# A change to a kernel

A Trainium2 kernel in raw Bass. Each change is traced through the code before it is run; then its result is given, and at the end why.

## The inputs

The reference program's inputs, by name, type and shape:

~~~text
x: float32 [32, 128, 128]
ctx_1024: float32 [32, 128, 128]
L0_attn_Wq: float32 [128, 1024]
L0_attn_Wk: float32 [128, 1024]
L0_attn_Wv: float32 [128, 1024]
L0_attn_Wo: float32 [1024, 128]
L0_attn_betas: float32 [1, 16, 1, 64]
L0_xattn_Wq: float32 [128, 128]
L0_xattn_Wk: float32 [128, 128]
L0_xattn_Wv: float32 [128, 128]
L0_ffn_Wg: float32 [128, 8]
L0_ffn_bg: float32 [8]
L0_ffn_W1: float32 [8, 128, 512]
L0_ffn_b1: float32 [8, 512]
L0_ffn_W2: float32 [8, 512, 128]
L0_ffn_b2: float32 [8, 128]
~~~

## The kernel

This version passes the check below. Parts that the changes do not touch are left out, as marked.

~~~python
from contextlib import ExitStack
import numpy as np
import concourse.bass as bass
from concourse import mybir
F32 = mybir.dt.float32
F32R = mybir.dt.float32r
U32 = mybir.dt.uint32
ALU = mybir.AluOpType
ACT = mybir.ActivationFunctionType
X = mybir.AxisListType.X
P = 128
B = 32
D = 128
H = 16
SEG = 2
L = 64
DK = 64
C = 16
J = L // H
HF = C * DK
# ... lines 21 to 29 left out
def shape_constants():
    ident = np.eye(P, dtype=np.float32)
    tok = np.arange(P)
    head, seg = (tok % L) // J, tok // L
# ... lines 34 to 36 left out
    half = D // 2
    scale_vec = (np.arange(0, D, 2, dtype=np.float32) + np.float32(0.4 * D)) / np.float32(1.4 * D)
    pos = np.arange(P, dtype=np.float32)
    scale = scale_vec[None, :] ** (pos / np.float32(512.0))[:, None]
# ... lines 41 to 44 left out
    for s in (scale, np.float32(1.0) / scale):
# ... lines 46 to 68 left out
NCONST = _at
def run_steps(eng, step, n, peeled=1):
# ... lines 71 to 79 left out
def is_step(t, *values):
    return isinstance(t, int) and t in values
# ... lines 82 to 84 left out
def norm_dve(dve, stats, n, ready, sq_ready):
    mean, var, rstd, tmp = (n[k][:, :] for k in ("mean", "var", "rstd", "tmp"))
    def col(c):
        return stats[:, :, c:c + 1].rearrange("p b o -> p (b o)")
    dve.tensor_tensor(mean, col(1), col(4), ALU.add)
    dve.tensor_tensor(tmp, col(1), col(4), ALU.subtract)
    dve.tensor_tensor(var, col(2), col(5), ALU.add).then_inc(ready, 1)
    dve.wait_ge(ready, 1)
    dve.tensor_scalar(mean, mean, 0.5, None, ALU.mult)
    dve.tensor_scalar(var, var, 1.0 / D, EPS, ALU.mult, ALU.add)
    dve.scalar_tensor_tensor(rstd, tmp, 0.25, tmp, ALU.mult, ALU.mult).then_inc(ready, 1)
    dve.wait_ge(ready, 2)
    dve.tensor_tensor(var, var, rstd, ALU.add).then_inc(ready, 1)
# ... lines 98 to 100 left out
    dve.tensor_tensor(tmp, rstd, rstd, ALU.mult).then_inc(ready, 1)
    dve.wait_ge(ready, 5)
    dve.tensor_tensor(tmp, tmp, var, ALU.mult).then_inc(ready, 1)
    dve.wait_ge(ready, 6)
    dve.tensor_scalar(tmp, tmp, -0.5, 1.5, ALU.mult, ALU.add).then_inc(ready, 1)
# ... lines 106 to 112 stand in the diff
        def sem(name):
            return ctx.enter_context(nc.semaphore(name))
        def cst(name):
            return const[:, CONST_AT[name][0]:CONST_AT[name][1]]
        w_k, w_q, w_v = (ctx.enter_context(nc.sbuf_tensor(n, [P, 2, HF], F32R)) for n in ("w_k", "w_q", "w_v"))
        w_o = sb("w_o", [P, C // 2, D])
# ... lines 119 to 128 stand in the diff
        zg_all = sb("zg_all", [P, H, 2, DK])
        qT = sb("qT", [DK, P, C])
        kT = sb("kT", [DK, P, C])
        s_max = sb("s_max", [P, H])
        s_exp = sb("s_exp", [P, H, L])
        row_sum = sb("row_sum", [P, H])
        row_rec = sb("row_rec", [P, H])
        sq_sum = sb("sq_sum", [P, H])
        sq_rec = sb("sq_rec", [P, H])
        ps = sb("ps", [P, H, 2 * DK])
        psT = sb("psT", [P, H, P])
        pos_qv = [sb(f"pos_qv{i}", [P, H, 2 * DK]) for i in range(2)]
        lhs = sb("lhs", [P, SEG, H, DK])
        attT = sb("attT", [P, C // 2, P])
# ... lines 143 to 150 left out
        beta_loaded = sem("beta_loaded")
        xt_ready, xt_evac, xt_low, w_split = sem("xt_ready"), sem("xt_evac"), sem("xt_low"), sem("w_split")
        tanh_ready, gate_ready = sem("tanh_ready"), sem("gate_ready")
        x_pad, x_staged = sem("x_pad"), sem("x_staged")
        k_proj, q_proj, v_proj = sem("k_proj"), sem("q_proj"), sem("v_proj")
        k_evac, q_evac, v_evac = sem("k_evac"), sem("q_evac"), sem("v_evac")
        exp_cut, sk_ready, sq_ready, k_summed = sem("exp_cut"), sem("sk_ready"), sem("sq_ready"), sem("k_summed")
# ... lines 158 to 164 stand in the diff
        row_summed, row_inv, p_ready = sem("row_summed"), sem("row_inv"), sem("p_ready")
        sq_summed, sq_inv, sqn_ready = sem("sq_summed"), sem("sq_inv"), sem("sqn_ready")
        ps_turned, psT_evac = sem("ps_turned"), sem("psT_evac")
        mem_ready, mem_evac = sem("mem_ready"), sem("mem_evac")
        att_ready, att_evac = sem("att_ready"), sem("att_evac")
# ... lines 170 to 172 left out
        def _(sp):
            ident = slice(*CONST_AT["ident"])
            rest = slice(CONST_AT["ident"][1], NCONST)
            sp.dma_start(const[:, ident], consts[:, ident]).then_inc(ident_loaded, 16)
            for i in range(XL):
                b = slice(i * B // XL, (i + 1) * B // XL)
                sp.dma_start(r_all[:, b, :], x[b].rearrange("b p d -> p b d")).then_inc(x_loaded[i], 16)
            for dst, w, ready in zip(raw, (Wk, Wq, Wv), (wk_loaded, wq_loaded, wv_loaded)):
# ... lines 181 to 190 stand in the diff
                sp.wait_ge(stored_qv, 16 * (t + 1))
                for n in range(SEG):
# ... lines 193 to 200 stand in the diff
                sp.dma_start(zg_all[L:, :, :, :], scratch_z[bass.ds(t, 1)].to_broadcast([L, H, 2, DK])).then_inc(z_loaded, 16)
            run_steps(sp, step, B)
        @block.gpsimd
# ... lines 204 to 210 stand in the diff
                pool.tensor_copy(x_cur[p][:, :, :], xT[:, bass.ds(t, 1), :, :].rearrange("p o a c -> p (o a) c")).then_inc(x_staged, 1)
            pool.memset(xT[:, B:B + 1, :, :].bitcast(F32), 0.0).then_inc(x_pad, 1)
            pool.wait_ge(x_pad, 1)
            pool.wait_ge(xt_low, B // 4)
            stage_x(0, 0)
            def step(half, p, one, two):
                t = 2 * half + p
                if one:
                    stage_x(t + 1, 1 - p)
                if two:
                    q = 1 - p
                    u = t - 1
                    pool.wait_ge(sq_inv, t)
                    if not is_step(u, 0):
# ... lines 225 to 240 stand in the diff
                            pool.wait_ge(ps_turned, 4 * t)
                        s = slice(8 * hh, 8 * hh + 8)
                        pool.tensor_tensor(ps[:, s, 0:DK], s_exp[:, s, :],
                                           row_rec[:, s].unsqueeze(2).to_broadcast([P, 8, L]), ALU.mult).then_inc(p_ready, 1)
            run_steps(pool, step, B)
        @block.tensor
        def _(pe):
            pe.wait_ge(ident_loaded, 16)
            for g in range(B // 4):
                if 4 * g % (B // XL) == 0:
                    pe.wait_ge(x_loaded[4 * g // (B // XL)], 16)
                for i in range(4):
                    last = pe.transpose(banks[g][:, i * P:(i + 1) * P], r_all[:, 4 * g + i, :], cst("ident"))
                last.then_inc(xt_ready, 1)
# ... lines 255 to 261 stand in the diff
                    pe.wait_ge(att_evac, 4 * w + f - 1)
                for i in range(8):
                    h = 8 * hh + i
                    last = pe.matmul(mix_bank[f % 2][0:DK, i * L:(i + 1) * L], lhs[:, 1 - n, h, :],
                                     psT[:, h, n * L:(n + 1) * L], start=True, stop=True)
                last.then_inc(att_ready, 1)
            def output(w):
                pe.wait_ge(att_evac, 4 * w + 4)
                for c in range(C // 2):
                    last = pe.matmul(proj_bank[1][:, 0:D], attT[:, c, :], w_o[:, c, :], start=(c == 0), stop=(c == C // 2 - 1))
                last.then_inc(out_ready, 1)
            def step(half, p, one, two):
# ... lines 274 to 291 left out
                def turn_ps(f):
# ... lines 293 to 299 left out
                    if f == 0:
                        pe.wait_ge(sqn_ready, t)
# ... lines 302 to 306 left out
                def remember(f):
# ... lines 308 to 316 left out
                    for n, k in ((0, P), (1, L)):
                        for i in range(4):
                            at = (2 * i + n) * DK
                            last = pe.matmul(mix_bank[f % 2][DK:, at:at + DK], pos_qv[q][0:k, 4 * f + i, 0:DK],
                                             pos_qv[q][0:k, 4 * f + i, DK:], start=True, stop=True)
                    last.then_inc(mem_ready, 1)
                def score(hh):
# ... lines 324 to 327 left out
                    for i in range(8):
                        if i == 0:
                            tok = J * 8 * hh
                            pe.matmul(score_bank[hh][:, 0:L], qT[:, tok:tok + 2 * J, :], kT[:, tok:tok + J, :],
                                      start=True, stop=True)
                        for n in range(1 if i == 0 else 0, SEG):
                            tok = n * L + J * (8 * hh + i)
                            last = pe.matmul(score_bank[hh][n * L:(n + 1) * L, i * L:(i + 1) * L],
                                             qT[:, tok:tok + J, :], kT[:, tok:tok + J, :], start=True, stop=True)
                    last.then_inc(scored, 1)
                if one:
# ... lines 339 to 344 left out
                    if not is_step(t, 0):
                        pe.wait_ge(v_evac, t)
# ... lines 347 to 372 left out
                if three:
                    if one:
                        pe.wait_ge(v_evac, t + 1)
# ... lines 376 to 378 left out
                if one:
# ... lines 380 to 383 left out
                    pe.wait_ge(v_evac, t + 1)
# ... lines 385 to 412 left out
        def _(act):
# ... lines 414 to 416 left out
            def exp_scores(b, hh):
                act.wait_ge(shifted, 2 * b + hh + 1)
                s = slice(8 * hh, 8 * hh + 8)
                act.activation(s_exp[:, s, :], s_exp[:, s, :], ACT.Exp, scale=float(SM_SCALE)).then_inc(exped, 1)
            def evac_att(w, f):
                n, hh = f // 2, f % 2
                act.wait_ge(att_ready, 4 * w + f + 1)
                at = n * L + hh * 32
                src = mix_bank[f % 2][0:DK, :].rearrange("p (t c two) -> p two c t", c=C // 2, two=2)
                for odd in range(2):
                    last = act.activation(attT[odd * DK:(odd + 1) * DK, :, at:at + 32], src[:, odd, :, :], ACT.Copy)
                last.then_inc(att_evac, 1)
            def step(half, p, one, two):
# ... lines 430 to 432 left out
                def evac_qk(slot, hh):
                    proj, evac = ((q_proj, q_evac), (k_proj, k_evac))[slot]
                    bank = (turn_bank, proj_bank)[slot][hh][:, :].rearrange("p (c k) -> p c k", c=8)
                    s = slice(slot * DK, (slot + 1) * DK)
                    c = slice(8 * hh, 8 * hh + 8)
# ... lines 438 to 456 left out
                        evac_qk(0, hh)
                    if three and hh == 1:
                        evac_att(t - 2, 1)
                for hh in range(2):
                    if one:
# ... lines 462 to 467 stand in the diff
                            last.then_inc(v_evac, 1)
# ... lines 469 to 477 stand in the diff
                        if f == 0 and not is_step(t, 0):
                            act.wait_ge(scored, 2 * t)
                        act.activation(qT[:, :, 4 * f:4 * f + 4],
                                       qk_bank[f][0:DK, :].rearrange("p (c s) -> p s c", c=4), ACT.Copy).then_inc(qT_evac, 1)
                        if f >= 2:
                            act.activation(kT[:, :, 4 * f:4 * f + 4],
                                           qk_bank[f][DK:, :].rearrange("p (c s) -> p s c", c=4), ACT.Copy).then_inc(kT_late, 1)
                if two:
                    for f in range(4):
                        act.wait_ge(ps_turned, 4 * u + f + 1)
                        if f == 0 and not is_step(u, 0):
                            act.wait_ge(att_ready, 4 * u)
# ... lines 490 to 498 left out
        def _(dve):
# ... lines 500 to 512 left out
            def residual(b):
                dve.wait_ge(out_ready, b + 1)
                rb = r_all[:, bass.ds(b, 1), :].rearrange("p o d -> p (o d)")
                dve.tensor_tensor(rb, proj_bank[1][:, 0:D], rb, ALU.add).then_inc(res_ready, 1)
                dve.wait_ge(res_ready, b + 1)
                dve.wait_ge(gate_ready, 2)
                dve.bn_stats(stats[:, bass.ds(b, 1), :].rearrange("p o d -> p (o d)"), rb)
            def step(half, p, one, two):
# ... lines 521 to 530 left out
                def evac_memory(f):
                    dve.wait_ge(mem_ready, 4 * u + f + 1)
                    if f == 0:
                        dve.wait_ge(z_loaded, 16 * t)
                        if not is_step(u, 0):
                            dve.wait_ge(att_ready, 4 * u)
                    s = slice(4 * f, 4 * f + 4)
                    dve.tensor_tensor(lhs[DK:, :, s, :].rearrange("p n h k -> p h n k"),
                                      mix_bank[f % 2][DK:, :].rearrange("p (h n k) -> p h n k", n=SEG, h=4),
                                      zg_all[L:, s, :, :], ALU.mult).then_inc(mem_evac, 1)
                if two:
                    dve.wait_ge(qv_loaded[q], 32 * (hq + 1))
                    if not is_step(u, 0):
                        dve.wait_ge(sqn_ready, u)
                    dve.tensor_reduce(sq_sum[:, :], pos_qv[q][:, :, 0:DK], X, ALU.add).then_inc(sq_summed, 1)
                    dve.wait_ge(sq_summed, t)
                    dve.reciprocal(sq_rec[:, :], sq_sum[:, :]).then_inc(sq_inv, 1)
                if one:
# ... lines 549 to 551 left out
                    dve.scalar_tensor_tensor(e_qk[:, :, DK:], qk_tok[:, :, DK:], 1.0, e_qk[:, :, DK:],
                                             ALU.add, ALU.max).then_inc(sk_ready, 1)
# ... lines 554 to 556 left out
                    dve.tensor_reduce(k_sum[:, :], e_qk[:, :, DK:].rearrange("p c k -> p k c"), X, ALU.add).then_inc(k_summed, 1)
                if one:
                    dve.wait_ge(q_evac, 2 * t + 2)
                    dve.tensor_scalar(e_qk[:, :, 0:DK], e_qk[:, :, 0:DK], 1.0, None, ALU.min).then_inc(exp_cut, 1)
                    dve.wait_ge(exp_cut, 2 * t + 2)
# ... lines 562 to 568 stand in the diff
                    evac_k(1)
                if not is_step(t, 0, 1):
                    residual(t - 2)
# ... lines 572 to 578 stand in the diff
                    if not is_step(t, 0):
                        dve.wait_ge(z_ready, t)
                    dve.reciprocal(z[:, :, :], proj_bank[0][0:L, 0:2 * DK].rearrange("p (a k) -> p a k", a=2)).then_inc(z_rec, 1)
                    dve.wait_ge(z_rec, t + 1)
                    if not is_step(t, 0):
                        dve.wait_ge(stored_z, 16 * t)
                    dve.tensor_tensor(zg[:, :, :], z[:, :, :], gate[:, :].unsqueeze(1).to_broadcast([L, 2, DK]),
                                      ALU.mult).then_inc(z_ready, 1)
# ... lines 587 to 591 left out
                if one:
                    for hh in range(2):
                        s = slice(8 * hh, 8 * hh + 8)
# ... lines 595 to 600 left out
                        dve.tensor_tensor(s_exp[:, s, :], bank, s_max[:, s].unsqueeze(2).to_broadcast([P, 8, L]),
                                          ALU.subtract).then_inc(shifted, 1)
                    for hh in range(2):
                        s = slice(8 * hh, 8 * hh + 8)
                        dve.wait_ge(exped, 2 * t + hh + 1)
                        dve.tensor_reduce(row_sum[:, s], s_exp[:, s, :], X, ALU.add).then_inc(row_summed, 1)
# ... lines 607 to 610 left out
def retention_phase(nc, const, r_all, stats, ctx_in, Wq, Wk, Wv, preload, sorted_x):
    with ExitStack() as ctx:
        def sb(name, shape):
            return ctx.enter_context(nc.sbuf_tensor(name, shape, F32))
        def sem(name):
            return ctx.enter_context(nc.semaphore(name))
        def cst(name):
            return const[:, CONST_AT[name][0]:CONST_AT[name][1]]
        def four(ap):
            return ap.unsqueeze(1).to_broadcast([P, G, P])
# ... lines 621 to 642 left out
        v_done, v_evac = sem("v_done"), sem("rv_evac")
# ... lines 644 to 647 left out
        def _(sp):
            sp.dma_start(wq[:, :], Wq).then_inc(w_loaded, 16)
            sp.dma_start(wk[:, :], Wk).then_inc(w_loaded, 16)
            sp.dma_start(wv[:, :], Wv).then_inc(w_loaded, 16)
            def step(half, p, one, two):
                t = 2 * half + p
                if one:
                    if not is_step(t, 0, 1):
                        sp.wait_ge(cx_turned, t - 1)
                    sp.dma_start(cx[p][:, :, :], ctx_in[bass.ds(G * t, G)].rearrange("b p d -> p b d")).then_inc(cx_loaded[p], 16)
            run_steps(sp, step, NG)
            for target, source in preload:
                sp.dma_start(target, source).then_inc(preloaded, 16)
            sp.wait_ge(padded, 2)
            sp.dma_start(sorted_x.rearrange("(t p) d -> p t d", p=P), padding[:, :, :]).then_inc(preloaded, 16)
            sp.wait_ge(preloaded, 16 * (len(preload) + 1))
        @block.gpsimd
        def _(pool):
# ... lines 666 to 668 left out
            def step(half, p, one, two):
                t = 2 * half + p
                if one:
                    pool.wait_ge(x1_ready, t + 1)
                    pool.tensor_copy(r_all[:, bass.ds(G * t, G), :], x1[p][:, :, :]).then_inc(x1_kept, 1)
                    pool.wait_ge(scaled, 4 * t + 2)
                    if not is_step(t, 0, 1):
                        pool.wait_ge(scored, t - 1)
                    pool.tensor_tensor(qh[p][:, :, :], q_cos[:, :, :], q_sin[:, :, :], ALU.add).then_inc(qh_ready, 1)
                    pool.wait_ge(scaled, 4 * t + 4)
                    pool.tensor_tensor(kh[p][:, :, :], k_cos[:, :, :], k_sin[:, :, :], ALU.add).then_inc(kh_ready, 1)
            run_steps(pool, step, NG)
        @block.tensor
        def _(pe):
            def step(half, p, one, two):
# ... lines 684 to 687 left out
                if one:
# ... lines 689 to 695 left out
                    if not is_step(t, 0):
                        pe.wait_ge(v_evac, t)
# ... lines 698 to 708 left out
                if one:
# ... lines 710 to 713 left out
                    for n, (name, w, src) in enumerate((("q", wq, x1T), ("qr", wq_rot, x1T), ("k", wk, cxT), ("kr", wk_rot, cxT))):
# ... lines 715 to 718 left out
                        pe.matmul(bank[name][:, :], w[:, :], src[:, :, :].rearrange("p g t -> p (g t)"),
# ... lines 720 to 723 left out
                if two:
                    pe.wait_ge(decayed, u + 1)
                    pe.wait_ge(v_evac, u + 1)
# ... lines 727 to 733 left out
        def _(act):
            norm_act(act, norm, dev_in, dev_out)
            def step(half, p, one, two):
                t = 2 * half + p
                if one:
                    act.wait_ge(cx_turned, t + 1)
                    if not is_step(t, 0):
                        act.wait_ge(v_done, t)
                    act.activation(cxT[:, :, :], bank["cxt"][:, :].rearrange("p (g t) -> p g t", g=G), ACT.Copy).then_inc(cxT_evac, 1)
                    act.wait_ge(x1_turned, t + 1)
                    act.activation(x1T[:, :, :], bank["x1t"][:, :].rearrange("p (g t) -> p g t", g=G), ACT.Copy).then_inc(x1T_evac, 1)
                    act.wait_ge(v_done, t + 1)
                    if not is_step(t, 0, 1):
                        act.wait_ge(out_done, t - 1)
                    act.activation(vh[p][:, :, :], bank["x1t"][:, :].rearrange("p (g t) -> p g t", g=G), ACT.Copy).then_inc(v_evac, 1)
            run_steps(act, step, NG)
        @block.vector
        def _(dve):
            norm_dve(dve, stats, norm, dev_in, dev_out)
            dve.wait_ge(w_loaded, 48)
            for w, rot in ((wq, wq_rot), (wk, wk_rot)):
                pairs = w[:, :].rearrange("p (i two) -> p i two", two=2)
                turned = rot[:, :].rearrange("p (i two) -> p i two", two=2)
                dve.tensor_scalar(turned[:, :, 0:1], pairs[:, :, 1:2], -1.0, None, ALU.mult).then_inc(rot_ready, 1)
                dve.tensor_copy(turned[:, :, 1:2], pairs[:, :, 0:1]).then_inc(rot_ready, 1)
            def residual(w):
# ... lines 760 to 762 left out
                dve.tensor_tensor(rb, bank["out"][:, :].rearrange("p (g t) -> p g t", g=G), rb, ALU.add).then_inc(r_ready, 1)
# ... lines 764 to 768 left out
            def step(half, p, one, two):
                t = 2 * half + p
                u = t - 1
                if one:
                    if not is_step(t, 0, 1):
                        dve.wait_ge(x1_kept, t - 1)
                        dve.wait_ge(x1_turned, t - 1)
                    for i in range(G):
                        b = G * t + i
                        last = dve.tensor_scalar(x1[p][:, i, :], r_all[:, bass.ds(b, 1), :].rearrange("p o d -> p (o d)"),
                                                 norm["mean"][:, bass.ds(b, 1)], norm["rstd"][:, bass.ds(b, 1)], ALU.subtract, ALU.mult)
                    last.then_inc(x1_ready, 1)
                if not is_step(t, 0, 1):
                    residual(t - 2)
                if two:
                    dve.wait_ge(scored, u + 1)
                    if not is_step(t, 1):
                        dve.wait_ge(out_done, u)
                    dve.tensor_tensor(sc[:, :, :], bank["score"][:, :].rearrange("p (g t) -> p g t", g=G), four(cst("decay")),
                                      ALU.mult).then_inc(decayed, 1)
                if one:
                    for n, (name, table, dst) in enumerate((("q", "qcos", q_cos), ("qr", "qsin", q_sin),
                                                            ("k", "kcos", k_cos), ("kr", "ksin", k_sin))):
                        dve.wait_ge(projected, 4 * t + n + 1)
                        if not is_step(t, 0):
                            dve.wait_ge(qh_ready if n < 2 else kh_ready, t)
                        dve.tensor_tensor(dst[:, :, :], bank[name][:, :].rearrange("p (g t) -> p g t", g=G), four(cst(table)),
                                          ALU.mult).then_inc(scaled, 1)
            run_steps(dve, step, NG)
            residual(NG - 1)
def gate_phase(nc, const, r_all, x2_row, stats, top, tile_expert, biases, Wg, bg, b1, sorted_x):
    with ExitStack() as ctx:
        def sb(name, shape):
            return ctx.enter_context(nc.sbuf_tensor(name, shape, F32))
        def sem(name):
            return ctx.enter_context(nc.semaphore(name))
# ... lines 805 to 816 left out
        after, expert_f = sb("after", [P, NT, E - 1]), sb("expert_f", [P, NT])
# ... lines 818 to 831 left out
        def _(sp):
            sp.dma_start(wg[:, :], Wg).then_inc(w_loaded, 16)
            sp.dma_start(bg_rep[:, :], bg.rearrange("(o e) -> o e", o=1).to_broadcast([P, E])).then_inc(w_loaded, 16)
            sp.dma_start(b1_rows[:, :], b1.rearrange("e (f p) -> (e f) p", p=P)).then_inc(w_loaded, 16)
# ... lines 836 to 839 left out
            def step(half, p, one, two):
                t = 2 * half + p
                u = t - 1
                q = 1 - p
                if one:
                    pe.wait_ge(x2_ready, t + 1)
                    if not is_step(t, 0, 1):
                        pe.wait_ge(x2T_evac, t - 1)
                    for i in range(G):
                        last = pe.transpose(turn[p][:, i * P:(i + 1) * P], x2[p][:, i, :], cst("ident"))
                    last.then_inc(x2_turned, 1)
                if two:
                    pe.wait_ge(x2T_evac, u + 1)
                    if not one:
                        pe.wait_ge(logit_ready, u - 1)
                    for i in range(G):
                        last = pe.matmul(logit_bank[q][:, i * E:(i + 1) * E], x2T[q][:, i, :], wg[:, :], start=True, stop=True)
                    last.then_inc(gated, 1)
# ... lines 858 to 865 left out
            def step(half, p, one, two):
                t = 2 * half + p
                if one:
                    act.wait_ge(x2_turned, t + 1)
                    if not is_step(t, 0, 1):
                        act.wait_ge(gated, t - 1)
                    act.activation(x2T[p][:, :, :], turn[p][:, :].rearrange("p (g t) -> p g t", g=G), ACT.Copy).then_inc(x2T_evac, 1)
# ... lines 873 to 876 left out
        def _(pool):
            def step(half, p, one, two):
                t = 2 * half + p
                if one:
                    pool.wait_ge(x2_ready, t + 1)
                    pool.tensor_copy(x2_row[:, bass.ds(G * t, G), 0:D], x2[p][:, :, :]).then_inc(x2_kept, 1)
# ... lines 883 to 891 left out
        def _(dve):
# ... lines 893 to 896 left out
            def add_bias(w, p):
                dve.wait_ge(gated, w + 1)
                dve.tensor_tensor(logits[:, bass.ds(G * w, G), :], logit_bank[p][:, 0:G * E].rearrange("p (g e) -> p g e", e=E),
                                  bg_rep[:, :].unsqueeze(1).to_broadcast([P, G, E]), ALU.add).then_inc(logit_ready, 1)
            def step(half, p, one, two):
                t = 2 * half + p
                if one:
                    if not is_step(t, 0, 1):
                        dve.wait_ge(x2_turned, t - 1)
                        dve.wait_ge(x2_kept, t - 1)
                    for i in range(G):
                        b = G * t + i
                        last = dve.tensor_scalar(x2[p][:, i, :], r_all[:, bass.ds(b, 1), :].rearrange("p o d -> p (o d)"),
                                                 norm["mean"][:, bass.ds(b, 1)], norm["rstd"][:, bass.ds(b, 1)], ALU.subtract, ALU.mult)
                    last.then_inc(x2_ready, 1)
                if not is_step(t, 0, 1):
                    add_bias(t - 2, p)
# ... lines 914 to 923 left out
            dve.tensor_reduce(total[:, :], ex[:, :, :], X, ALU.add).then_inc(done, 1)
# ... lines 925 to 927 left out
            dve.tensor_tensor(ex[:, :, :], ex[:, :, :], bc(inv), ALU.mult).then_inc(done, 1)
# ... lines 929 to 933 left out
            dve.tensor_scalar(hot[:, :, :], hot[:, :, :], -float(E), float(E), ALU.mult, ALU.add).then_inc(done, 1)
            dve.wait_ge(done, 8)
            dve.tensor_tensor(hot[:, :, :], hot[:, :, :], iota, ALU.add).then_inc(done, 1)
# ... lines 937 to 944 left out
            while shift < B:
# ... lines 946 to 948 left out
                dve.tensor_tensor(z[:, shift:, :], a[:, shift:, :], a[:, 0:B - shift, :], ALU.add).then_inc(done, 1)
# ... lines 950 to 952 left out
            dve.tensor_tensor(is_full[:, :, :], upto[:, B - 1, :].unsqueeze(2).to_broadcast([P, E, B]),
                              cst("full").unsqueeze(1).to_broadcast([P, E, B]), ALU.is_gt).then_inc(done, 1)
            dve.tensor_tensor(spare[:, :, :], upto[:, :, :], count[:, :, :], ALU.subtract).then_inc(done, 1)
            dve.wait_ge(done, n + 1)
            dve.tensor_reduce(tiles[:, :], is_full[:, :, :], X, ALU.add).then_inc(done, 1)
            dve.wait_ge(done, n + 2)
            dve.tensor_tensor(row_of[:, :, :], spare[:, :, :], rank_bank[:, 0, :, :], ALU.add).then_inc(done, 1)
            dve.wait_ge(done, n + 3)
            dve.tensor_tensor(by_expert[:, :, :], tiles[:, :].unsqueeze(1).to_broadcast([P, E, E]),
                              cst("upto").rearrange("p (e f) -> p e f", f=E), ALU.mult).then_inc(done, 1)
            dve.wait_ge(done, n + 5)
            dve.tensor_reduce(tile_end[:, :], by_expert[:, :, :], X, ALU.add).then_inc(done, 1)
            dve.wait_ge(done, n + 6)
            dve.tensor_tensor(tile_start[:, :], tile_end[:, :], tiles[:, :], ALU.subtract).then_inc(done, 1)
            dve.tensor_tensor(after[:, :, :], cst("tile_at").unsqueeze(2).to_broadcast([P, NT, E - 1]),
                              tile_end[:, 0:E - 1].unsqueeze(1).to_broadcast([P, NT, E - 1]), ALU.is_ge).then_inc(done, 1)
            dve.wait_ge(done, n + 7)
            dve.scalar_tensor_tensor(row_of[:, :, :], tile_start[:, :].unsqueeze(1).to_broadcast([P, B, E]), float(P),
                                     row_of[:, :, :], ALU.mult, ALU.add).then_inc(done, 1)
            dve.wait_ge(done, n + 8)
            dve.tensor_reduce(expert_f[:, :], after[:, :, :], X, ALU.add).then_inc(done, 1)
            dve.wait_ge(done, n + 9)
            dve.tensor_tensor(row_of[:, :, :], row_of[:, :, :], hot[:, :, :], ALU.mult).then_inc(done, 1)
            dve.wait_ge(done, n + 11)
            dve.tensor_reduce(place_f[:, :], row_of[:, :, :], X, ALU.add).then_inc(done, 1)
# ... lines 978 to 980 left out
def expert_phase(nc, const, w1, w2, biases, tile_expert, sorted_x, y_rows):
    with ExitStack() as ctx:
        def sb(name, shape):
            return ctx.enter_context(nc.sbuf_tensor(name, shape, F32))
        def sem(name):
            return ctx.enter_context(nc.semaphore(name))
        def two(name, shape):
            return [sb(f"{name}{i}", shape) for i in range(2)]
        def banks(name):
            return [ctx.enter_context(nc.psum_tensor(f"{name}{i}", [P, BANK], F32)) for i in range(2)]
# ... lines 991 to 1009 left out
        def _(sp):
            rows = sorted_x.rearrange("(t p) d -> p t d", p=P)
            for i, ready in enumerate(x_loaded):
                a, z = cuts[i], cuts[i + 1]
                sp.dma_start(xs[:, a:z, :], rows[:, a:z, :]).then_inc(ready, 16)
        @block.gpsimd
        def _(pool):
# ... lines 1017 to 1019 left out
            def step(half, p, one, two):
                t = 2 * half + p
                if two:
                    u, q = t - 1, 1 - p
                    if is_step(t, 3):
                        for ready in x_loaded[1:]:
                            pool.wait_ge(ready, 16)
                    if not is_step(t, 1, 2):
                        pool.wait_ge(stored[q], 16 * (half if p == 1 else half - 1))
                    pool.tensor_copy(row[q][:, :], xs[:, bass.ds(u, 1), D:].rearrange("p o d -> p (o d)")).then_inc(row_ready, 1)
                    pool.wait_ge(row_ready, u + 1)
                    pool.wait_ge(y_added, u + 1)
                    pool.tensor_tensor(carrier[:, :], xs[:, NT, 0:1], xs[:, NT, 1:2], ALU.add)
                    pool.indirect_dma_start(y_rows, bass.IndirectOffsetOnAxis(ap=row[q][:, :], axis=0),
                                            y[q][:, :], None).then_inc(stored[q], 16)
# ... lines 1035 to 1038 left out
        def _(pe):
# ... lines 1040 to 1045 left out
            def step(half, p, one, two):
                t = 2 * half + p
                u, q = t - 1, 1 - p
                if two:
                    e = expert_of(pe, u)
                if one:
                    pe.wait_ge(w1_staged, t + 1)
                    pe.wait_ge(xT_evac, t + 1)
                    if not is_step(t, 0, 1):
                        pe.wait_ge(hid_done, FT * (t - 1))
                    for part in range(2):
                        for f in range(FT // 2 * part, FT // 2 * (part + 1)):
                            last = pe.matmul(h_bank[p][part][:, f * P:(f + 1) * P], w1_cur[p][:, f * P:(f + 1) * P], xT[p][:, :],
                                             start=True, stop=True)
                        last.then_inc(hid, 1)
                    turn(t + 1, 1 - p)
                if two:
                    pe.wait_ge(hid_done, FT * (u + 1))
                    if not one:
                        pe.wait_ge(y_added, u - 1)
                    for f in range(FT):
                        last = pe.matmul(y_bank[q][:, 0:D], hT[q][:, f, :],
                                         w2[:, bass.ds(e, 1), f, :].rearrange("p o d -> p (o d)"),
                                         start=(f == 0), stop=(f == FT - 1))
                    last.then_inc(y_done, 1)
            run_steps(pe, step, NT)
        @block.scalar
        def _(act):
            def stage_x(t, p):
# ... lines 1075 to 1077 left out
                act.activation(x_cur[p][:, :], xs[:, bass.ds(t, 1), 0:D].rearrange("p o d -> p (o d)"), ACT.Copy).then_inc(x_staged, 1)
            def stage_b(t, p):
# ... lines 1080 to 1083 left out
                act.activation(b_cur[p][:, :], biases[:, bass.ds(e, 1), :].rearrange("p o d -> p (o d)"), ACT.Copy).then_inc(b_staged, 1)
# ... lines 1085 to 1088 left out
            def step(half, p, one, two):
                t = 2 * half + p
                if one:
                    for f in range(FT):
                        part = f // (FT // 2)
                        if f % (FT // 2) == 0:
                            act.wait_ge(hid, 2 * t + part + 1)
                        if f == 0:
                            act.wait_ge(b_staged, t + 1)
                            if not is_step(t, 0, 1):
                                act.wait_ge(y_done, t - 1)
                        act.activation(hT[p][:, f, :], h_bank[p][part][:, f * P:(f + 1) * P], ACT.Silu,
                                       bias=b_cur[p][:, f:f + 1]).then_inc(hid_done, 1)
                    if is_step(t, 1):
                        act.wait_ge(pad_done, 1)
                        for ready in x_loaded[1:]:
                            act.wait_ge(ready, 16)
                    if not is_step(t, NT - 1):
                        stage_x(t + 2, p)
                        stage_b(t + 1, 1 - p)
            run_steps(act, step, NT)
        @block.vector
        def _(dve):
            def stage_w1(t, p):
# ... lines 1113 to 1115 left out
                dve.tensor_copy(w1_cur[p][:, :], w1[:, bass.ds(e, 1), :].rearrange("p o d -> p (o d)")).then_inc(w1_staged, 1)
# ... lines 1117 to 1121 left out
            def step(half, p, one, two):
                t = 2 * half + p
                u, q = t - 1, 1 - p
                if one:
                    if is_step(t, NT - 1):
                        dve.wait_ge(hid, 2 * t)
                    else:
                        stage_w1(t + 1, 1 - p)
                    evac(t + 1, 1 - p)
                if two:
                    dve.wait_ge(y_done, u + 1)
                    if not is_step(t, 1, 2):
                        dve.wait_ge(stored[q], 16 * (half if p == 1 else half - 1))
                    dve.tensor_tensor(y[q][:, :], y_bank[q][:, 0:D], b_cur[q][:, FT:],
                                      ALU.add).then_inc(y_added, 1)
            run_steps(dve, step, NT, peeled=2)
def finish_phase(nc, r_all, x2_row, stats, top, y_rows, out):
    with ExitStack() as ctx:
        def sb(name, shape):
            return ctx.enter_context(nc.sbuf_tensor(name, shape, F32))
        def sem(name):
            return ctx.enter_context(nc.semaphore(name))
# ... lines 1144 to 1153 left out
        def normalise(eng, g, done):
            for b in range(G * g, G * g + G):
                last = eng.tensor_scalar(o[:, b, :], r_all[:, b, :], norm["mean"][:, b:b + 1], norm["rstd"][:, b:b + 1],
                                         ALU.subtract, ALU.mult)
            last.then_inc(done, 1)
        @block.sync
        def _(sp):
            for g in range(NG):
                b = G * g
                sp.dma_start(y_tok[:, b:b + G, :], y_rows[b * P:(b + G) * P, :].rearrange("(b p) d -> p b d", p=P)).then_inc(y_loaded[g], 16)
            ready = {o_ready: 0, o_ready_pool: 0}
            for g in range(NG):
                by = o_ready_pool if g in pool_norms else o_ready
                ready[by] += 1
                sp.wait_ge(by, ready[by])
                sp.dma_start(out[G * g:G * g + G].rearrange("b p d -> p b d"), o[:, G * g:G * g + G, :]).then_inc(stored, 16)
            sp.wait_ge(stored, 16 * NG)
# ... lines 1171 to 1174 left out
        def _(pool):
            for n, g in enumerate(pool_adds):
                s = slice(G * g, G * g + G)
                pool.wait_ge(y_loaded[g], 16)
                pool.tensor_tensor(y_tok[:, s, :], y_tok[:, s, :], top[:, s].unsqueeze(2).to_broadcast([P, G, D]), ALU.mult).then_inc(scaled, 1)
                pool.wait_ge(scaled, n + 1)
                pool.tensor_tensor(r_all[:, s, :], y_tok[:, s, :], x2_row[:, s, 0:D], ALU.add).then_inc(added_pool, 1)
# ... lines 1182 to 1185 left out
        def _(dve):
            own = others = 0
            for g in range(NG):
# ... lines 1189 to 1191 left out
                else:
                    dve.wait_ge(y_loaded[g], 16)
                    for b in range(G * g, G * g + G):
                        last = dve.scalar_tensor_tensor(r_all[:, b, :], y_tok[:, b, :], top[:, b:b + 1], x2_row[:, b, 0:D],
                                                        ALU.mult, ALU.add)
# ... lines 1197 to 1199 left out
                for b in range(G * g, G * g + G):
                    last = dve.bn_stats(stats[:, b, :], r_all[:, b, :])
                last.then_inc(stats_done, 1)
            dve.wait_ge(stats_done, NG)
            norm_dve(dve, stats, norm, dev_in, dev_out)
            for g in range(NG):
                if g not in pool_norms:
                    normalise(dve, g, o_ready)
def build(nc, x, context, Wq, Wk, Wv, Wo, betas, xWq, xWk, xWv, Wg, bg, W1, b1, W2, b2, consts, out):
    with ExitStack() as ctx:
        const = ctx.enter_context(nc.sbuf_tensor("const", [P, NCONST], F32))
# ... lines 1211 to 1220 stand in the diff
        top = ctx.enter_context(nc.sbuf_tensor("top", [P, B], F32))
        tile_expert = ctx.enter_context(nc.sbuf_tensor("tile_expert", [P, NT], U32))
        preload = ((w1[:, :, :], W1.rearrange("e d h -> d e h")),
                   (w2[:, :, :, :], W2.rearrange("e (f p) d -> p e f d", p=P)),
                   (biases[:, :, FT:], b2.rearrange("(o e) d -> o e d", o=1).to_broadcast([P, E, D])))
        retention_phase(nc, const, r_all, stats, context, xWq, xWk, xWv, preload, sorted_x)
        x2_row = ctx.enter_context(nc.sbuf_tensor("x2_row", [P, B, D + 1], F32))
        gate_phase(nc, const, r_all, x2_row, stats, top, tile_expert, biases, Wg, bg, b1, sorted_x)
        expert_phase(nc, const, w1, w2, biases, tile_expert, sorted_x, y_rows)
        finish_phase(nc, r_all, x2_row, stats, top, y_rows, out)
# ... lines 1231 to 1233 left out
def kernel(**inputs):
# ... lines 1235 to 1240 left out
    for name in _NAMES:
        a = _np.ascontiguousarray(inputs[name])
        arrays[f"in_{name}_dram"] = a
        args.append(nc.dram_tensor(f"in_{name}_dram", a.shape, _mybir.dt.from_np(a.dtype), kind="ExternalInput").ap())
    a = shape_constants()
    arrays["in_consts_dram"] = a
    args.append(nc.dram_tensor("in_consts_dram", a.shape, _mybir.dt.from_np(a.dtype), kind="ExternalInput").ap())
    args.append(nc.dram_tensor("out_0_dram", (B, P, D), F32, kind="ExternalOutput").ap())
# ... lines 1249 to 1251 left out
~~~

## The check

Each version is built for the chip and then run in the instruction-level simulator with its race detector on. The run must end, and the outputs must be finite and agree with the reference within bounds. A version can fail by a data race, a semaphore race, a deadlock, NaN or inf, wrong values, a read of memory that it has not written, or a refusal by the build. The simulator fills memory that was never written with NaN and refuses most reads of bytes that still belong to an earlier tile.

## Change 1, to the kernel above

~~~diff
--- before.py
+++ after.py
@@ -106,7 +106,7 @@
     dve.wait_ge(ready, 7)
     dve.tensor_tensor(rstd, rstd, tmp, ALU.mult).then_inc(ready, 1)
     dve.wait_ge(ready, 8)
-def attention_phase(nc, consts, const, r_all, stats, x, Wq, Wk, Wv, Wo, betas, scratch_qv, scratch_z):
+def attention_phase(nc, consts, const, r_all, stats, x, Wq, Wk, Wv, Wo, betas, scratch_qv, scratch_vg, scratch_z):
     with ExitStack() as ctx:
         def sb(name, shape):
             return ctx.enter_context(nc.sbuf_tensor(name, shape, F32))
@@ -119,10 +119,11 @@
         xT = ctx.enter_context(nc.sbuf_tensor("xT", [P, B + 1, 2, P], F32R))
         x_cur = [ctx.enter_context(nc.sbuf_tensor(f"x_cur{i}", [P, 2, P], F32R)) for i in range(2)]
         gate = sb("gate", [L, DK])
-        ungate = sb("ungate", [P, H, DK])
+        ungate = sb("ungate", [P, DK])
         qk_tok = sb("qk_tok", [P, C, 2 * DK])
         e_qk = sb("e_qk", [P, C, 2 * DK])
         qv_out = sb("qv_out", [P, C, 2 * DK])
+        vg_out = sb("vg_out", [P, C, DK])
         k_sum = sb("k_sum", [P, DK])
         z = sb("z", [L, 2, DK])
         zg = sb("zg", [L, 2, DK])
@@ -158,7 +159,7 @@
         zc_ready, z_rec, z_ready = sem("zc_ready"), sem("z_rec"), sem("z_ready")
         stored_qv, stored_z, z_loaded = sem("stored_qv"), sem("stored_z"), sem("z_loaded")
         qv_loaded = [sem(f"qv_loaded{i}") for i in range(2)]
-        v_ready = sem("v_ready")
+        vg_ready, stored_vg, vg_loaded = sem("vg_ready"), sem("stored_vg"), sem("vg_loaded")
         turned, qT_evac = sem("turned"), sem("qT_evac")
         kT_early, kT_late = sem("kT_early"), sem("kT_late")
         scored, maxed, shifted, exped = sem("scored"), sem("maxed"), sem("shifted"), sem("exped")
@@ -181,10 +182,18 @@
                 sp.dma_start(dst, w.rearrange("d (a b) -> d a b", b=P)).then_inc(ready, 16)
             sp.dma_start(const[:, rest], consts[:, rest]).then_inc(const_loaded, 16)
             sp.dma_start(w_o[:, :, :], Wo.rearrange("(c p) m -> p c m", p=P)).then_inc(wo_loaded, 16)
-            def step(half, p, one, two):
+            def load_vg(t):
+                sp.wait_ge(stored_vg, 16 * t)
+                if not is_step(t, 1):
+                    sp.wait_ge(att_ready, 4 * (t - 1))
+                for n in range(SEG):
+                    src = scratch_vg[bass.ds(t, 1), n * L:(n + 1) * L]
+                    sp.dma_start(lhs[0:L, 1 - n, :, :], src.rearrange("o (h j) c e -> (o j c) h e", j=J)).then_inc(vg_loaded, 16)
+            def step(half, p, one, two):
+                t = 2 * half + p
                 if not one:
+                    load_vg(t)
                     return
-                t = 2 * half + p
                 sp.wait_ge(v_evac, t + 1)
                 sp.wait_ge(sq_ready, t + 1)
                 sp.dma_start(scratch_qv[bass.ds(t, 1)].rearrange("o p c e -> (o p) c e"), qv_out[:, :, :]).then_inc(stored_qv, 16)
@@ -193,8 +202,12 @@
                     src = scratch_qv[bass.ds(t, 1), n * L:(n + 1) * L]
                     sp.dma_start(pos_qv[p][n * L:(n + 1) * L, :, :],
                                  src.rearrange("o (h j) c e -> (o j c) h e", j=J)).then_inc(qv_loaded[p], 16)
+                if two:
+                    load_vg(t)
                 sp.wait_ge(z_ready, t + 1)
                 sp.dma_start(scratch_z[bass.ds(t, 1)].rearrange("o h n v -> (o h) n v"), zg[0:L:J, :, :]).then_inc(stored_z, 16)
+                sp.wait_ge(vg_ready, t + 1)
+                sp.dma_start(scratch_vg[bass.ds(t + 1, 1)].rearrange("o p c e -> (o p) c e"), vg_out[:, :, :]).then_inc(stored_vg, 16)
                 if two:
                     sp.wait_ge(mem_evac, 4 * t)
                 sp.wait_ge(stored_z, 16 * (t + 1))
@@ -204,7 +217,8 @@
         def _(pool):
             for j in range(J):
                 pool.dma_start(gate[j:L:J, :], betas.rearrange("o h q v -> (o h) (q v)")).then_inc(beta_loaded, 16)
-            pool.dma_start(ungate[:, :, :], betas.rearrange("o h q v -> (o q) h v").to_broadcast([P, H, DK])).then_inc(beta_loaded, 16)
+                for n in range(SEG):
+                    pool.dma_start(ungate[n * L + j:(n + 1) * L:J, :], betas.rearrange("o h q v -> (o h) (q v)")).then_inc(beta_loaded, 16)
             def stage_x(t, p):
                 if not is_step(t, 0, 1):
                     pool.wait_ge(v_proj, 2 * (t - 1))
@@ -225,16 +239,14 @@
                         pool.wait_ge(ps_turned, 4 * u)
                     pool.tensor_tensor(ps[:, :, DK:], pos_qv[q][:, :, 0:DK],
                                        sq_rec[:, :].unsqueeze(2).to_broadcast([P, H, DK]), ALU.mult).then_inc(sqn_ready, 1)
-                    if is_step(u, 0):
+                if one:
+                    if is_step(t, 0):
                         pool.wait_ge(gate_ready, 2)
-                    if not is_step(u, 0):
-                        pool.wait_ge(att_ready, 4 * u)
-                    pool.wait_ge(sqn_ready, t)
-                    for n in range(SEG):
-                        s = slice(n * L, (n + 1) * L)
-                        pool.tensor_tensor(lhs[0:L, 1 - n, :, :], pos_qv[q][s, :, DK:], ungate[s, :, :], ALU.mult).then_inc(v_ready, 1)
-                        pool.wait_ge(v_ready, 2 * u + n + 1)
-                if one:
+                    pool.wait_ge(v_evac, t + 1)
+                    if not is_step(t, 0):
+                        pool.wait_ge(stored_vg, 16 * t)
+                    pool.tensor_tensor(vg_out[:, :, :], qv_out[:, :, DK:],
+                                       ungate[:, :].unsqueeze(1).to_broadcast([P, C, DK]), ALU.mult).then_inc(vg_ready, 1)
                     for hh in range(2):
                         pool.wait_ge(row_inv, 2 * t + hh + 1)
                         if hh == 0 and not is_step(t, 0):
@@ -255,7 +267,7 @@
             def attend(w, f):
                 n, hh = f // 2, f % 2
                 if f == 0:
-                    pe.wait_ge(v_ready, 2 * w + 2)
+                    pe.wait_ge(vg_loaded, 32 * (w + 1))
                     pe.wait_ge(psT_evac, 4 * w + 4)
                     pe.wait_ge(mem_evac, 4 * w + 4)
                 if f >= 2:
@@ -462,6 +474,7 @@
                         act.wait_ge(v_proj, 2 * t + hh + 1)
                         if hh == 0 and not is_step(t, 0):
                             act.wait_ge(stored_qv, 16 * t)
+                            act.wait_ge(vg_ready, t)
                         last = act.activation(qv_out[:, 8 * hh:8 * hh + 8, DK:], proj_bank[hh][:, :].rearrange("p (c k) -> p c k", c=8),
                                               ACT.Copy)
                         if hh == 1:
@@ -469,9 +482,9 @@
                     if three:
                         evac_att(t - 2, 2 + hh)
                 if is_step(t, 0):
-                    act.wait_ge(beta_loaded, 16 * (J + 1))
+                    act.wait_ge(beta_loaded, 16 * J * (SEG + 1))
                     act.activation(gate[:, :], gate[:, :], ACT.Tanh, scale=0.5).then_inc(tanh_ready, 1)
-                    act.activation(ungate[:, :, :], ungate[:, :, :], ACT.Tanh, scale=0.5).then_inc(tanh_ready, 1)
+                    act.activation(ungate[:, :], ungate[:, :], ACT.Tanh, scale=0.5).then_inc(tanh_ready, 1)
                 if one:
                     for f in range(4):
                         act.wait_ge(turned, 4 * t + f + 1)
@@ -562,7 +575,7 @@
                     if not is_step(t, 0):
                         dve.wait_ge(stored_qv, 16 * t)
                     if not is_step(t, 0, 1):
-                        dve.wait_ge(v_ready, 2 * t - 2)
+                        dve.wait_ge(sqn_ready, t - 1)
                     dve.scalar_tensor_tensor(qv_out[:, :, 0:DK], qk_tok[:, :, 0:DK], 1.0, e_qk[:, :, 0:DK],
                                              ALU.add, ALU.max).then_inc(sq_ready, 1)
                     evac_k(0)
@@ -572,7 +585,7 @@
                 if one:
                     if is_step(t, 0):
                         dve.wait_ge(tanh_ready, 2)
-                        dve.tensor_scalar(ungate[:, :, :], ungate[:, :, :], -0.5, 0.5, ALU.mult, ALU.add).then_inc(gate_ready, 1)
+                        dve.tensor_scalar(ungate[:, :], ungate[:, :], -0.5, 0.5, ALU.mult, ALU.add).then_inc(gate_ready, 1)
                         dve.tensor_scalar(gate[:, :], gate[:, :], 0.5, 0.5, ALU.mult, ALU.add).then_inc(gate_ready, 1)
                         dve.wait_ge(gate_ready, 2)
                     dve.wait_ge(zc_ready, t + 1)
@@ -1211,10 +1224,11 @@
         r_all = ctx.enter_context(nc.sbuf_tensor("r_all", [P, B, D], F32))
         stats = ctx.enter_context(nc.sbuf_tensor("stats", [P, B, 6], F32))
         scratch_qv = nc.dram_tensor("scratch_qv", (B, P, C, 2 * DK), F32, kind="Internal").ap()
+        scratch_vg = nc.dram_tensor("scratch_vg", (B + 1, P, C, DK), F32, kind="Internal").ap()
         scratch_z = nc.dram_tensor("scratch_z", (B, H, 2, DK), F32, kind="Internal").ap()
         sorted_x = nc.dram_tensor("sorted_x", (NT * P, D + 1), F32, kind="Internal").ap()
         y_rows = nc.dram_tensor("y_rows", ((B + NT) * P, D), F32, kind="Internal").ap()
-        attention_phase(nc, consts, const, r_all, stats, x, Wq, Wk, Wv, Wo, betas, scratch_qv, scratch_z)
+        attention_phase(nc, consts, const, r_all, stats, x, Wq, Wk, Wv, Wo, betas, scratch_qv, scratch_vg, scratch_z)
         w1 = ctx.enter_context(nc.sbuf_tensor("w1", [P, E, HID], F32))
         w2 = ctx.enter_context(nc.sbuf_tensor("w2", [P, E, FT, D], F32))
         biases = ctx.enter_context(nc.sbuf_tensor("biases", [P, E, FT + D], F32))
~~~

### Trace

1. The hunks in order.
 - `attention_phase` gains the argument `scratch_vg`.
 - `ungate` shrinks to [P, DK]; a new SBUF tensor `vg_out` is [P, C, DK].
 - `v_ready` gives way to `vg_ready`, `stored_vg`, `vg_loaded`.
 - SP gains `load_vg(t)`, run in steps with `two` and in the tail step, and a store of `vg_out` to `scratch_vg[t+1]`.
 - Pool's DMAs fill `ungate` in 8 pieces.
 - Pool loses the two multiplies into `lhs[0:L]` with their waits, and gains one multiply into `vg_out`.
 - `attend` waits on `vg_loaded`.
 - ACT adds `wait_ge(vg_ready, t)`, a new `beta_loaded` count and a 2-D tanh.
 - DVE waits on `sqn_ready` instead of `v_ready`, and has a 2-D `ungate` affine.
 - `build` adds the DRAM tensor of B+1 items.

2. Space and names. Per partition `ungate` goes from 16·64·4 = 4096 to 256 bytes and `vg_out` adds 4096, so growth is 256 bytes. Two more semaphores are held. The full totals rest on omitted lines, and the growth is small. `scratch_vg` is created in `build` and passed in the same argument position as in the signature. No printed use of `v_ready` remains.

3. Filling `ungate`. For each j in 0..3 and n in 0..1 the destination is rows `n*L+j : (n+1)*L : J`, 16 rows of 64, stepping partitions in dim 0 only. The source `(o h) (q v)` matches the one loaded into `gate[j:L:J, :]`, so it is [16, 64]. The 8 pieces cover rows 0..127 once. Row n·64+4h+j holds head h. Increments: 4 gate DMAs plus 8 is 12·16 = 192; the wait is 16·4·3 = 192. All twelve must be complete, so sharing the semaphore does no harm. Tanh, then `-0.5, 0.5`, is ordered by `tanh_ready` 2.

4. Is the value the same? Formerly `pos_qv` row (j c), head h was multiplied by ungate of head h. Now token row p of segment n is multiplied by ungate row p, whose head is (p%64)//4. The load's `(h j) c e -> (o j c) h e` sends that row to head h, position 16j+c. Strides in `scratch_vg`: c is 64, j is 1024 = 16·64, so j and c merge; the result is [64, 16, 64], equal to `lhs[0:L, 1-n, :, :]`. The old code also put segment n at `1 - n`. The product has the same factors.

5. Index shift. Step 0 stores item 0 at index 1; step 1 runs `load_vg(1)`, reading index 1. Step 16 reads index 16, which step 15 stored. Step 31 stores index 32; the tail step with t = 32 reads `ds(32, 1)` of 33 entries. Index 0 is never read. `stored_vg >= 16*t` at `load_vg(t)` demands all t earlier stores, and the next store cannot have been issued because SP issues it later. That wait is exact, and the DRAM read sees landed bytes.

6. Overwriting `lhs[0:L]`. Item t-1 is loaded in step t after `att_ready >= 4*(t-1)`, so every attend through item t-2 has finished; at t = 1 there is no earlier reader. The upper partitions belong to DVE's `evac_memory`, so they are disjoint. `attend(w)` waits for `32*(w+1)`: w = 0 needs 32, both pieces of the first load. Could a later load's partial increments satisfy it? Load t = 2 waits for `att_ready` 4, which follows attend(0)'s wait. Closed for every w by the same chain.

7. `vg_out` and `qv_out`. Pool's multiply in step t waits for `v_evac` t+1, so both ACT halves are done (the increment is on hh = 1 and the ACT queue is strict FIFO). Before rewriting `vg_out` it waits for `stored_vg` 16t: step 1 needs 16, the store of item 0. The SP store waits for `vg_ready` t+1. The new reader of `qv_out[:, :, DK:]` is protected by ACT's `wait_ge(vg_ready, t)` before the next overwrite, at hh = 0, which precedes both halves. DVE writes only `0:DK`. The operands are SBUF, so GpSimd may use them; the Trainium skill's GPSIMD page bars it only from PSUM.

8. Removed waits. `gate_ready` 2 moves to Pool step 0 and precedes the first use of `ungate`. `att_ready` 4u protected only the `lhs` writes now issued by SP. `sqn_ready` t in Pool protected nothing else printed: the `ps` writes have their own `ps_turned` waits.

9. Does `pos_qv` stay safe? SP reloads `pos_qv[p]` in step t after `sq_ready` t+1. DVE reaches that after `sqn_ready` t-1, the count once Pool has processed item t-2, its last Pool reader now that the v multiply is gone. DVE's own reduction of item t-2 finished before `sqn`. PE's `remember` for t-2 is covered if all four `evac_memory` calls ran in DVE step t-1; those call lines are omitted, but they are unaltered, and `mem_evac` is counted 4 per item. The WAR holds.

10. Can the new SP wait lock up? In step t SP waits for attends of t-2. Their needs are `vg_loaded` 32(t-1), loaded in SP step t-1; `psT_evac` and `mem_evac` 4(t-1), item t-2; and ACT's first two evacuations of that item, in step t. None asks for SP's later work in step t: `z_loaded` needed by DVE in step t is 16t, from step t-1.

11. Other directions. Pool step t waits for `stored_vg` 16t, issued at the end of SP step t-1, before SP's `mem_evac` wait. SP step t-1 needs `vg_ready` t and `z_ready` t, both from step t-1. ACT step t needs `vg_ready` t, a Pool result of step t-1 that itself needs `v_evac` t, already given. In step 0 Pool waits for `gate_ready` before any softmax multiply; ACT and DVE produce the gate from the beta DMAs and tanh, with nothing printed that needs Pool's later step-0 work. No cycle is found.

12. Tail. With t = 32, `load_vg` waits for `stored_vg` 512 and `att_ready` 124, reached by attend(30) in PE step 32, whose load came from SP step 31. The PE then needs `vg_loaded` 1024 for attend(31), exactly 32 loads. `t` is assigned before `if not one`, so the name exists there.

13. Weighing. No fault follows from the printed lines. The riskiest new access is the DMA into `lhs[0:L]` while the previous attend may read it, and `sp.wait_ge(att_ready, 4 * (t - 1))` closes it; the second, ACT's overwrite of `qv_out`, is closed by `act.wait_ge(vg_ready, t)`. What remains is PE ordering in omitted lines and the unformed space total. The forecast is a pass.

Verdict before the run: it passes the check (chance of passing: 89 in 100).

### Result

The version passed the check. It also gave the right result on a Trainium2 chip.

## Why change 1 passed

A near version failed with a data race:

~~~text
RaceCondition: Single-core race (core 0)
WRITE(qv_out) without proper synchronization with prior op READ(qv_out) which is Pool instruction #21, but this WRITE is only synchronized with Pool instructions through #19.
Prior Instruction I-220 :  PL TensorTensor wait:S[v_evac]>=1 out=[dt.float32@vg_out_set:[[1024, 128], [1, 1024]]] in=[dt.float32@qv_out_set+64:[[2048, 128], [128, 16], [1, 64]], dt.float32@ungate_set:[[64, 128], [0, 16], [1, 64]]] op=AluOpType.mult  update:S[vg_ready]++1
[cut]
~~~

From that version to this one (the hunks that bear on the fault; 3 others are left out):

~~~diff
--- before.py
+++ after.py
@@ -475,4 +475,5 @@
                         if hh == 0 and not is_step(t, 0):
                             act.wait_ge(stored_qv, 16 * t)
+                            act.wait_ge(vg_ready, t)
                         last = act.activation(qv_out[:, 8 * hh:8 * hh + 8, DK:], proj_bank[hh][:, :].rearrange("p (c k) -> p c k", c=8),
                                               ACT.Copy)
~~~

The likeliest place to break was `qv_out[:, :, DK:]`. Change 1 gives it a second reader: besides SP's store to `scratch_qv`, Pool now multiplies it by `ungate` into `vg_out`.

Before ACT's next copy into that half, the old `act.wait_ge(stored_qv, 16 * t)` covers only SP's DMA. It says nothing of Pool. The added `act.wait_ge(vg_ready, t)` does: at step 1 it needs 1, the increment of Pool's multiply for item 0. At step 31 it needs 31, so items 0 to 30 have been read. It stands at `hh == 0`, before both halves.

The near version lacked that line. Its message names the Pool `TensorTensor` I-220, waiting `S[v_evac]>=1` and reading `qv_out_set+64`, as a read that a later write of `qv_out` did not wait for: the write was synchronized through Pool #19, not #21. The writer is cut from the message; likely it is ACT's copy in step 1, since DVE writes only `0:DK`.

The three other differing hunks are left out above as not bearing on the fault; the added line is the one that orders ACT's write after this Pool read. The rule comes from the message: a write must be ordered after the completion of every earlier read of the same bytes by another engine.

The trace in hindsight. The forecast was right. Step 7 decided it: it found the new reader of `qv_out` and the ACT wait that holds it.

Step 9 left PE's `remember` resting on omitted `evac_memory` calls, yet a printed line helps: in step t - 1 SP itself passes `sp.wait_ge(mem_evac, 4 * t)` at value 4(t - 1), covering items through t - 2.

Steps 10 and 12 lean on left-out PE and ACT lines for where `attend` and the first evacuation run. The result settles those doubts and the unformed space total: the build and the simulator passed, and the chip gave the right result.

To carry over. When a change adds a reader on another engine to a reused buffer, check that the next writer is ordered after that reader's completion, by a wait on its own semaphore or through a chain such as step 9's; here a wait for the older reader, `stored_qv`, does not cover it.
